# A change to a kernel

A Trainium2 kernel in raw Bass. Each change is traced through the code before it is run; then its result is given, and at the end why.

## The inputs

From the reference program:

~~~python
kernel_name = 'mk_cond_seq_d2_seqx_r8_4e9589'
~~~

The reference program's inputs, by name, type and shape:

~~~text
x: float32 [16, 128, 144]
cond_1152: float32 [16, 144]
L0_cond_w_adaln: float32 [144, 864]
L0_cond_b_adaln: float32 [864]
L0_cond_w_qkv: float32 [144, 432]
L0_cond_b_qkv: float32 [432]
L0_cond_w_proj: float32 [144, 144]
L0_cond_b_proj: float32 [144]
L0_cond_w_gate: float32 [144, 4]
L0_cond_w1: float32 [4, 144, 576]
L0_cond_b1: float32 [4, 576]
L0_cond_w2: float32 [4, 576, 144]
L0_cond_b2: float32 [4, 144]
L1_cond_ln1_w: float32 [144]
L1_cond_ln1_b: float32 [144]
L1_cond_wq: float32 [144, 144]
L1_cond_wk: float32 [144, 144]
L1_cond_wv: float32 [144, 144]
L1_cond_wo: float32 [144, 144]
L1_cond_wo_b: float32 [144]
L1_cond_ln2_w: float32 [144]
L1_cond_ln2_b: float32 [144]
L1_cond_fc1_w: float32 [144, 576]
L1_cond_fc1_b: float32 [576]
L1_cond_fc2_w: float32 [576, 144]
L1_cond_fc2_b: float32 [144]
L1_cond_ada_w: float32 [144, 864]
L1_cond_ada_b: float32 [864]
~~~

## The kernel

This version passes the check below. Parts that the changes do not touch are left out, as marked.

~~~python
from contextlib import ExitStack
import concourse.bass as bass
from concourse import mybir
ALU = mybir.AluOpType
ACT = mybir.ActivationFunctionType
AX = mybir.AxisListType
F32 = mybir.dt.float32
F32R = mybir.dt.float32r
BF16 = mybir.dt.bfloat16
P = 128
BATCH, SEQ, C = 16, 128, 144
HEADS, HD = 16, 9
EXPERTS, HID = 4, 576
SCALE = HD ** -0.5
EPS = (1e-6, 1e-5)
CM = P
CR = C - CM
SLOT = 32
NS = P // SLOT
G = 4
NG = BATCH // G
GT = G * SEQ
PAIRS = 2
HP = HEADS // PAIRS
HB = HP // 2
LEAD = 4
RING = 5
NP = PAIRS * BATCH
GP = PAIRS * G
OW = HD + 1
PARTS = 3
SROWS = PARTS * PARTS * HD
MROWS = SROWS + 2
CT = HD * HEADS
ROWS8 = 8 * HEADS
VW = 32
MT0 = EXPERTS * HID // P
MT1 = 5
MSET = (0, 1, 3, 4)
def build(nc, x, cond, w_adaln, b_adaln, w_qkv, b_qkv, w_proj, b_proj, w_gate, w1, b1, w2, b2,
          ln1_w, ln1_b, wq, wk, wv, wo, wo_b, ln2_w, ln2_b, fc1_w, fc1_b, fc2_w, fc2_b,
          ada_w, ada_b, out):
    qk_dram = nc.dram_tensor("qk_scratch", [2 * NG, 2, G, PARTS, CT, SEQ], BF16).ap()
    gate_dram = nc.dram_tensor("gate_scratch", [2, 2, BATCH, C], F32).ap()
    with ExitStack() as ctx:
        def sb(name, shape, dt=F32):
            return ctx.enter_context(nc.sbuf_tensor(name, shape, dt))
        def sem(name):
            return ctx.enter_context(nc.semaphore(name))
        s_pair = ctx.enter_context(nc.psum_tensor("s_pair", [P, 1024], F32))
        st_pair = ctx.enter_context(nc.psum_tensor("st_pair", [P, 1024], F32))
        bank = [s_pair[:, 0:512], s_pair[:, 512:1024], st_pair[:, 0:512], st_pair[:, 512:1024]]
        bank += [ctx.enter_context(nc.psum_tensor(f"bank{i}", [P, 512], F32))[:, :] for i in range(4, 8)]
        O_BANK, PREP, SMALL = (4, 5), bank[6], bank[7]
        REST_BANK = {0: bank[3], 1: bank[1], 3 * NG + 1: bank[1], 3 * NG + 2: bank[1], 3 * NG + 3: bank[1]}
        HALF = 3 * C
        MOD_BANK = (bank[0][:, 0:P], PREP[:, 0:P])
        MODT_BANK = ((bank[1], bank[4]), (bank[2], SMALL))
        QK_BANK = ((PREP, bank[1], bank[2]), (PREP, bank[4], bank[5]), (PREP,) * 3, (PREP,) * 3,
                   (PREP, bank[1], bank[2]), (PREP, bank[2], bank[3]), (PREP,) * 3, (PREP,) * 3)
        V_BANK = ((bank[3], SMALL),) + ((PREP, PREP),) * 3 + ((PREP, bank[3]),) + ((PREP, PREP),) * 3
        DOWN_BANK = bank[4], bank[5], SMALL
        xs = sb("xs", [P, BATCH * C])
        ident = sb("ident", [P, P])
        identb = sb("identb", [P, P], BF16)
        stats = sb("stats", [P, G, 6])
        msum, mdif, sq2, mean, vdif, vown = [sb(n, [P, G]) for n in
                                             "msum mdif sq2 mean vdif vown".split()]
        rstd = sb("rstd", [P, G])
        var_eps = sb("var_eps", [P, G])
        minus_half = sb("minus_half", [P, G])
        xn = sb("xn", [P, G, CM])
        xr = sb("xr", [P, G, NS, SLOT])
        h32 = sb("h32", [P, GT])
        hhi = sb("hhi", [P, GT], F32R)
        hlo = sb("hlo", [P, GT], F32R)
        r32 = sb("r32", [P, GT])
        hR = sb("hR", [P, GT], F32R)
        a_main = sb("a_main", [P, 4, BATCH])
        b_main = sb("b_main", [P, 4, BATCH])
        a_rest = sb("a_rest", [P, 4, BATCH])
        b_rest = sb("b_rest", [P, 4, BATCH])
        mask = sb("mask", [P, 2])
        low_slots = sb("low_slots", [P, 1])
        lnm = sb("lnm", [P, 4])
        lnr = sb("lnr", [P, 4])
        c_nat = sb("c_nat", [BATCH, C + 1])
        cT = sb("cT", [P, BATCH])
        cTr = sb("cTr", [CR + 1, BATCH])
        mod_sb = sb("mod_sb", [BATCH, 2, HALF])
        c_tmp = mod_sb[:, 0, :]
        g_att = sb("g_att", [P, G, C])
        g_mlp = sb("g_mlp", [P, G, C])
        sq = [sb(f"sq{l}", [P, 3 * C]) for l in range(2)]
        sqr = [sb(f"sqr{l}", [P, 3 * C]) for l in range(2)]
        bw = sb("bw", [P, EXPERTS, C])
        wqk_hi = [sb(f"wqk_hi{l}", [P, 2 * C], F32R) for l in range(2)]
        wqk_lo = [sb(f"wqk_lo{l}", [P, 2 * C], F32R) for l in range(2)]
        wqk_r = [sb(f"wqk_r{l}", [P, 2 * C], F32R) for l in range(2)]
        wv_r = [sb(f"wv_r{l}", [P, C], F32R) for l in range(2)]
        wo_m = [sb(f"wo_m{l}", [P, C]) for l in range(2)]
        wo_r = [sb(f"wo_r{l}", [P, C]) for l in range(2)]
        N0, N1 = EXPERTS * HID, HID
        w1_hi = sb("w1_hi", [P, N0], F32R)
        w1_lo = sb("w1_lo", [P, N0], F32R)
        w1_r = sb("w1_r", [P, N0], F32R)
        f1_hi = sb("f1_hi", [P, N1], F32R)
        f1_lo = sb("f1_lo", [P, N1], F32R)
# ... lines 109 to 113 left out
        wg_r = sb("wg_r", [P, EXPERTS], F32R)
        w2_sb = sb("w2_sb", [P, EXPERTS * MT1, C])
        f2_sb = sb("f2_sb", [P, MT1, C])
        b2_sb = sb("b2_sb", [P, EXPERTS, C])
        hid = sb("hid", [P, MT0 * GT])
        hid4 = sb("hid4", [P, GT])
        NA = 6 * C
        ada_m = [hid[:, (2 * l) * NA:(2 * l + 1) * NA] for l in range(2)]
        ada_r = [hid[0:CR + 1, (2 * l + 1) * NA:(2 * l + 2) * NA] for l in range(2)]
        o = 4 * NA
        s1 = hid[:, o:o + N0]
        s1r = hid[:, o + N0:o + 2 * N0]
        o += 2 * N0
        sf = hid[:, o:o + N1]
        sfr = hid[:, o + N1:o + 2 * N1]
        parts = sb("parts", [P, 3, G, PARTS, SEQ], BF16)
        resid = sb("resid", [P, GT])
        QA = sb("QA", [P, G, HEADS, SEQ], BF16)
        KA = sb("KA", [P, G, HEADS, SEQ], BF16)
        HQ = HEADS * SEQ // 2
        fifth = [hid[:, i * HQ:(i + 1) * HQ].bitcast(BF16).rearrange("p (h t) -> p h t", h=HEADS)
                 for i in range(2)]
        QAs = [QA[:, j, :, :] for j in range(G)] + [fifth[0]]
        KAs = [KA[:, j, :, :] for j in range(G)] + [fifth[1]]
        V = sb("V", [P, 2 * G, HEADS, OW])
# ... lines 139 to 146 left out
        first_resid = (resid, osb, pr[:, 1, 0:GT])
        later_resid = (resid, hid[:, 2 * HQ:2 * HQ + GT], hid[:, 2 * HQ + GT:2 * HQ + 2 * GT])
        rinv = sb("rinv", [P, HEADS])
        an = sb("an", [P, 2 * P])
# ... lines 151 to 167 left out
        names = """rest_zero ld_x0 ld_x ld_c ld_ada0 ld_ada1 ld_ln ld_qkv0 ld_qkv1 ld_wo ld_s1 ld_w1 ld_f1 ld_w2
# ... lines 169 to 172 left out
            proj_mm att_t x_att g_att_ld0 g_att_ld1 g_mlp_ld gate_x cw_b mix_s mod_read
            gl_mm gl_c lg_T gate_s gate_e cw_s b2_s w1_mm gelu w2_mm acc_s acc_g x_mlp
            f1_mm f1_gelu f2_mm f2_t st_out""".split()
        s = {n: sem(n) for n in names}
        qk_ld = [sem(f"qk_ld{j}") for j in range(RING)]
        half_ld = [sem(f"half_ld{h}") for h in range(PAIRS)]
        def need(eng, name, value):
            if isinstance(value, int) and value <= 0:
                return
            eng.wait_ge(s[name], value)
        def xt(t):
            return xs[:, t * C:(t + 1) * C]
        def prep_order(L, p):
            a0 = NG * L
# ... lines 187 to 268 left out
            if p in (NP - 3, NP - 1):
                late.append(("UP_PE", (L, 0, (p - NP + 3) // 2)))
            return pre, first, mid, late, post
        def attention_step(L, p):
            B0, P0 = BATCH * L, NP * L
# ... lines 274 to 311 left out
        UP_EARLY = 5
        def prologue(L):
            if L == 1:
                return
            yield "STATS", 1
            for t in range(PARTS):
# ... lines 318 to 362 left out
        def mlp_order(L, g):
# ... lines 364 to 367 left out
            if g > 0:
                yield "G_MLP", NG * L + g
            tiles = MT0 if L == 0 else MT1
            for m in range(tiles):
                if L == 0 and m == 4:
# ... lines 373 to 405 left out
            if L == 1:
                between = {0: [("APPLY", (n + 2, (0, 1)))] if ahead else [],
                           1: [("SPLIT_R", n + 1)] if more else [],
                           2: [("APPLY", (n + 2, (2, 3)))] if ahead else []}
            elif g < NG - 2:
                between = {0: [("STATS", n + 2)], 2: [("MOMENTS", n + 2)], 4: [("APPLY", (n + 2, (0, 1)))],
                           6: [("APPLY", (n + 2, (2, 3)))]}
            elif g == NG - 2:
                between = {0: [("QK", (a, t)) for t in range(3)]
                           + [("PART_R", (a, 0)), ("PART_B", (a, 0)), ("STORE", (a, 0))],
# ... lines 416 to 431 left out
        def program():
            for L in range(2):
                yield from prologue(L)
                for p in range(-LEAD if L == 0 else 0, NP):
                    yield from attention_step(L, p)
                yield from attention_end(L)
                for g in range(NG):
                    yield from mlp_order(L, g)
        def rows(t):
            return P if t > 0 else 2 * HEADS
        def by_batch(tile, n):
            return tile[0:n, :].rearrange("c (j t) -> c j t", j=G)
        def resid_of(a, t):
            return (first_resid if a % NG < 2 else later_resid)[t]
        def slot_of(B):
            return B % BATCH % RING
        def uses_of_slot(B):
            in_layer = (BATCH - 1 - slot_of(B)) // RING + 1
            return B // BATCH * in_layer + B % BATCH // RING + (0 if slot_of(B) == 0 else 1)
        def max_landed(B):
            if B % BATCH == 0:
                return "m_first", 16 * (B // BATCH + 1)
            return "m_ld", 16 * (B - B // BATCH)
        def last_in_slot(B):
            b = B % BATCH
            if b >= RING:
                return B - RING
            return -1 if B < BATCH else max(n for n in range(BATCH) if n % RING == b)
        def phase(n):
            if n in (2 * NG - 1, 2 * NG):
                return (2, 0) if n == 2 * NG - 1 else (1, NG - 1)
            return n // NG, n % NG
        def place(ph, g):
            n = NG * ph + g
            return 4 * NG - 1 - n if n in (2 * NG - 1, 2 * NG) else n
        def values_before(n):
            ph, g = phase(n)
            if ph % 2 == 0:
                return 2 * (NG * (ph // 2) + g)
            return 2 * NG * (ph // 2 + 1) + (2 if n == 2 * NG else 0)
        def need_inputs_used(eng, n):
            ph, g = phase(n - 1)
            need(eng, "v_mm", values_before(n))
            if n > 0 and ph % 2:
                need(eng, *(("w1_mm", MT0 * (g + 1)) if ph == 1 else ("f1_mm", MT1 * (g + 1))))
        def split_by_pool(n):
            ph, g = phase(n)
            return ph % 2 == 0 and g > 1
        def piece(k):
            return slice(k * HID, (k + 1) * HID)
        WPIECES = 10
        NADA = 16 * 3
        QK_LOADS = 16 * (1 + PARTS)
        NW2 = 16 * (2 * EXPERTS + 4)
        NLN = 16 * (4 + 4 * NS)
        NQKV = (16 * (1 + 2 * NS), 16 * (3 + 3 * NS))
        block = ctx.enter_context(nc.Block())
        @block.sync
        def _(sp):
# ... lines 491 to 494 left out
            def load_ada(L, w, b):
                done = s[f"ld_ada{L}"]
                sp.dma_start(ada_m[L], w[0:CM, :]).then_inc(done, 16)
                sp.dma_start(ada_r[L][0:CR, :], w[CM:C, :]).then_inc(done, 16)
                sp.dma_start(ada_r[L][CR:CR + 1, :], b.unsqueeze(0)).then_inc(done, 16)
# ... lines 500 to 531 left out
            def late_loads():
                for i, v in enumerate((ln1_w, ln1_b, ln2_w, ln2_b)):
# ... lines 534 to 538 left out
                    if odd:
                        sp.dma_start(w2_sb[half:P, m, :], w2[i, 0:half, :]).then_inc(s["ld_w2"], 16)
                    else:
                        sp.dma_start(w2_sb[0:half, m + 4, :], w2[i, 4 * P:HID, :]).then_inc(s["ld_w2"], 16)
                    yield
                    sp.dma_start(lnm[:, i:i + 1], v[0:CM].unsqueeze(1)).then_inc(s["ld_ln"], 16)
# ... lines 545 to 566 left out
            def store_parts(a, t):
                sp.wait_ge(s["part_c"], 3 * a + t + 1)
                if t > 0:
                    sp.dma_start(qk_dram[a, t - 1, 0, :, 0:ROWS8, :].rearrange("p c t -> c p t"),
                                 parts[0:ROWS8, t, 0, :, :]).then_inc(s["scr_w"], 16)
                    return
                for which in range(2):
                    sp.dma_start(qk_dram[a, which, :, :, ROWS8:CT, :].rearrange("j p c t -> c (j p) t"),
                                 parts[which * HEADS:(which + 1) * HEADS, t, :, :, :]
                                 .rearrange("c j p t -> c (j p) t")).then_inc(s["scr_w"], 16)
            def store_rest(a, t):
                sp.wait_ge(s["part_c"], 3 * a + t + 1)
                sp.dma_start(qk_dram[a, t - 1, 1:, :, 0:ROWS8, :].rearrange("j p c t -> c (j p) t"),
                             parts[0:ROWS8, t, 1:, :, :].rearrange("c j p t -> c (j p) t")
                             ).then_inc(s["scr_rest"], 16)
# ... lines 582 to 606 left out
            def load_half(h):
                need(sp, "scr_w", 64)
                rows3, heads = PARTS * HD, slice(HP * h, HP * (h + 1))
                sp.dma_start(QAs[0][0:SROWS, heads, :],
                             qk_dram[0, 0, 0].rearrange("p (d h) t -> (p d) h t", h=HEADS)[:, heads, :]
                             .rearrange("r h t -> r (h t)").unsqueeze(1)
                             .to_broadcast([rows3, PARTS, HP * SEQ])).then_inc(half_ld[h], 16)
                for p in range(PARTS):
                    r = p * rows3
                    sp.dma_start(KAs[0][r:r + rows3, heads, :].rearrange("p h t -> p (h t)"),
                                 qk_dram[0, 1, 0].rearrange("b (d h) t -> d b h t", h=HEADS)[:, :, heads, :]
                                 .rearrange("d b h t -> d b (h t)")).then_inc(half_ld[h], 16)
            def store_max(B):
                sp.wait_ge(s["mt_c"], B + 1)
                sp.dma_start(QAs[slot_of(B)][SROWS:MROWS, :, :], mT[:, :]).then_inc(s["m_ld"], 16)
            def load_gate_att(a, half):
                L, t = a // NG, G * (a % NG) + 2 * half
                need(sp, "x_att", G * (a - 1) + 2 * half + 2)
                if a % NG == 0 and half == 0:
                    sp.wait_ge(s["gate_st"], 16 * (L + 1))
                sp.dma_start(g_att[:, 2 * half:2 * half + 2, :],
                             gate_dram[L, 0, t:t + 2, :].partition_broadcast(P)).then_inc(s[f"g_att_ld{half}"], 16)
            def load_gate_mlp(m):
                L, t = m // NG, G * (m % NG)
                need(sp, "x_mlp", G * m)
                sp.dma_start(g_mlp[:, :, :],
                             gate_dram[L, 1, t:t + G, :].partition_broadcast(P)).then_inc(s["g_mlp_ld"], 16)
            def store_gates(L):
                sp.wait_ge(s["gate_c"], 2 * L + 2)
                sp.dma_start(gate_dram[L].rearrange("w b c -> b w c"),
                             mod_sb[:, :, 2 * C:]).then_inc(s["gate_st"], 16)
            def store_out(g):
                for t, n in ((G * g, G),) if g < NG - 1 else ((G * g, G - 1), (BATCH - 1, 1)):
                    sp.wait_ge(s["x_mlp"], BATCH + t + n)
                    sp.dma_start(out.rearrange("b p c -> p b c")[:, t:t + n, :],
                                 xs[:, t * C:(t + n) * C].rearrange("p (b c) -> p b c", c=C)).then_inc(s["st_out"], 16)
# ... lines 643 to 667 left out
        def _(pool):
# ... lines 669 to 684 left out
            def inverse_deviation(n):
                pool.wait_ge(s["aggr_s"], n + 1)
                gp.tensor_tensor(rstd[:, :], var_eps[:, :], minus_half[:, :],
                                 ALU.pow).then_inc(s["rstd_s"], 1)
            def main_split(n):
                pool.wait_ge(s["h_hi"], n + 1)
                gp.tensor_tensor(hlo[:, :], h32[:, :], hhi[:, :].bitcast(F32), ALU.subtract).then_inc(s["h_lo"], 1)
                pool.wait_ge(s["h_lo"], n + 1)
            def rest_split(n):
                pool.wait_ge(s["r_hi"], n + 1)
                half = slice(2 * SLOT, P)
                gp.tensor_tensor(hR[half, :], r32[half, :], hR[half, :].bitcast(F32),
                                 ALU.subtract).then_inc(s["h_ready"], 1)
                pool.wait_ge(s["h_ready"], n + 1)
            def part_c(a, t):
                n = rows(t)
                pool.wait_ge(s["part_b"], 3 * a + t + 1)
                gp.tensor_tensor(parts[0:n, t, :, 2, :], by_batch(resid_of(a, t), n), parts[0:n, t, :, 1, :],
                                 ALU.subtract).then_inc(s["part_c"], 1)
                pool.wait_ge(s["part_c"], 3 * a + t + 1)
            def max_split(B):
                pool.wait_ge(s["max_s"], PAIRS * (B + 1))
                need(pool, "mt_mm", B)
                gp.tensor_copy(mp[:, 0, :], mx[:, :]).then_inc(s["msplit"], 1)
                pool.wait_ge(s["msplit"], 2 * B + 1)
                gp.tensor_tensor(mp[:, 1, :], mx[:, :], mp[:, 0, :], ALU.subtract).then_inc(s["msplit"], 1)
                pool.wait_ge(s["msplit"], 2 * B + 2)
            def residual_sum(B):
                t = B % BATCH
                pool.wait_ge(s["att_t"], B + 1)
                need(pool, "x_mlp", B // BATCH * BATCH)
                gp.tensor_tensor(xt(t), xt(t), tmp[:, :], ALU.add).then_inc(s["x_att"], 1)
                pool.wait_ge(s["x_att"], B + 1)
            def expert_bias(g):
                if g == 0:
                    pool.wait_ge(s["ld_w2"], NW2)
                for j in range(G):
# ... lines 722 to 732 left out
                    pool.wait_ge(s["b2_s"], 3 * t + 2)
                    need(pool, "acc_s", 4 * (t - G) + 1)
                    gp.tensor_tensor(bias4[:, j, :], bw2[:, 0, :], bw2[:, 1, :],
                                     ALU.add).then_inc(s["b2_s"], 1)
# ... lines 737 to 739 left out
            gp.memset(beat[:, :, :, :], 0.0)
            gp.memset(w2_sb[:, MT1 - 1:MT1 + 1, :], 0.0)
            gp.memset(w2_sb[:, 3 * MT1 - 1:3 * MT1 + 1, :], 0.0)
            gp.memset(mp_pad[:, :], 0.0)
            gp.memset(an[:, CM:2 * P], 0.0).then_inc(s["padded"], 1)
# ... lines 745 to 763 left out
        def _(act):
            sc = nc.scalar
            def h_main(n):
                ph, g = phase(n)
                need(act, "v_mm", values_before(n))
                need(act, "h_ready", n)
                if g == 0:
                    act.wait_ge(s["mod_read"], ph + 1)
                need(act, "T_done", 2 * n + 1)
                for j in range(G):
                    t = G * g + j
                    last = sc.activation(h32[:, j * SEQ:(j + 1) * SEQ], PREP[:, j * SEQ:(j + 1) * SEQ],
                                         ACT.Identity, bias=b_main[:, ph, t:t + 1], scale=a_main[:, ph, t:t + 1])
                last.then_inc(s["h_main"], 1)
            def h_rest(n):
                ph, g = phase(n)
                need(act, "T_done", 2 * n + 2)
                src = REST_BANK.get(n, PREP)
                for j in range(G):
                    t = G * g + j
                    last = sc.activation(r32[:, j * SEQ:(j + 1) * SEQ], src[:, j * SEQ:(j + 1) * SEQ],
                                         ACT.Identity, bias=b_rest[:, ph, t:t + 1], scale=a_rest[:, ph, t:t + 1])
                last.then_inc(s["h_rest"], 1)
            def h_round(n):
                need_inputs_used(act, n)
                act.wait_ge(s["h_main"], n + 1)
                sc.copy(hhi[:, :], h32[:, :]).then_inc(s["h_hi"], 1)
            def rest_round(n):
                act.wait_ge(s["h_rest"], n + 1)
                sc.copy(hR[:, :], r32[:, :]).then_inc(s["r_hi"], 1)
            def part_a(a, t, src):
                n = rows(t)
                if t < 2:
                    need(act, *(("scr_w", 64 * a) if t == 0 else ("scr_rest", 32 * a)))
                act.wait_ge(s["qk_mm"], 3 * a + t + 1)
                sc.copy(parts[0:n, t, :, 0, :], by_batch(src, n)).then_inc(s["part_a"], 1)
            def part_b(a, t):
                n = rows(t)
                act.wait_ge(s["part_r"], 3 * a + t + 1)
                sc.copy(parts[0:n, t, :, 1, :], by_batch(resid_of(a, t), n)).then_inc(s["part_b"], 1)
            def v_out(a, k, src):
                act.wait_ge(s["v_mm"], 2 * a + k + 1)
                if a == 0 and k == 0:
                    act.wait_ge(s["pooled"], 4)
                need(act, "pv_mm", GP * (a - 2) + PAIRS * 2 * (k + 1))
                b = G * (a % 2) + 2 * k
                sc.copy(V[:, b:b + 2, :, 0:HD].rearrange("p j h d -> p (j h) d"),
                        src[:, 0:2 * C].rearrange("p (h d) -> p h d", d=HD)).then_inc(s["v_ready"], 1)
            def m_out(B):
                act.wait_ge(s["mt_mm"], B + 1)
                need(act, *max_landed(B - 1))
                sc.copy(mT[:, :], SMALL[0:2 * HEADS, 0:SEQ // 2].bitcast(BF16)).then_inc(s["mt_c"], 1)
            def store_first_max(B):
                act.wait_ge(s["mt_c"], B + 1)
                sc.dma_start(QAs[slot_of(B)][SROWS:MROWS, :, :], mT[:, :]).then_inc(s["m_first"], 16)
            def exp_pair(Pn):
                act.wait_ge(s["st_mm"], Pn + 1)
                need(act, "pv_mm", Pn - 1)
                if Pn == NP:
                    act.wait_ge(s["acc_s"], 4 * BATCH)
                if Pn % NP == 1:
                    act.wait_ge(s["part_c"], 3 * NG * (Pn // NP) + 6)
                sc.activation(pr[:, Pn % 2, :], st_pair[:, :], ACT.Exp, scale=SCALE).then_inc(s["exp_s"], 1)
            def o_out(B):
                need(act, "pv_mm", PAIRS * (B + 1))
                need(act, "o_T", B)
                if B % BATCH == 0:
                    act.wait_ge(s["part_c"], 3 * NG * (B // BATCH) + 6)
                sc.copy(osb[:, :], bank[O_BANK[B % 2]][:, :]).then_inc(s["o_ev"], 1)
            def a_out(B):
                o_bank = bank[O_BANK[B % 2]]
                need(act, "a_T", B + 1)
                need(act, "proj_mm", B)
                sc.copy(aT[:, :], o_bank[:, 0:2 * SEQ]).then_inc(s["a_c"], 1)
            def mod_out(L, half):
                act.wait_ge(s["mod_mm"], 2 * L + half + 1)
                need(act, "gate_st", 16 * L)
                sc.copy(mod_sb[:, half, :], MODT_BANK[L][half][0:BATCH, 0:HALF]).then_inc(s["gate_c"], 1)
            def round_weights(k):
                if k == 0:
# ... lines 844 to 846 left out
                if k < 4:
                    last = sc.copy(w1_hi[:, piece(k)], s1[:, piece(k)])
                elif k < 8:
                    last = sc.copy(w1_r[:, piece(k - 4)], s1r[:, piece(k - 4)])
                elif k == 8:
                    act.wait_ge(s["ld_f1"], 16 * (1 + 2 * NS))
                    sc.copy(f1_hi[:, :], sf)
# ... lines 854 to 858 left out
            def gelu(L, g, m):
                if L == 0:
# ... lines 861 to 865 left out
                    act.wait_ge(s["w1_mm"], MT0 * g + m + 1)
                    sc.activation(hid[:, m * GT:(m + 1) * GT], bank[m % 4][:, :],
                                  ACT.Gelu_apprx_tanh).then_inc(s["gelu"], 1)
                    return
                if m == 0:
                    need(act, "w2_mm", 8 * NG)
                    need(act, "f2_mm", G * g)
                act.wait_ge(s["f1_mm"], MT1 * g + m + 1)
                n = P if m < 4 else HID - 4 * P
                dst = hid[:, m * GT:(m + 1) * GT] if m < 4 else hid4[0:n, :]
                sc.activation(dst, bank[m % 4][0:n, :], ACT.Gelu).then_inc(s["f1_gelu"], 1)
            def logits_out(g):
                act.wait_ge(s["gl_mm"], g + 1)
                need(act, "lg_T", g)
                sc.copy(lgT[:, :], SMALL[0:EXPERTS, :]).then_inc(s["gl_c"], 1)
            act.wait_ge(s["ld_c"], 16)
            sc.activation(c_tmp[:, C:2 * C], c_nat[:, 0:C], ACT.Exp, scale=-1.0).then_inc(s["silu"], 1)
            act.wait_ge(s["zeroed"], 1)
            for dst in (s1r, sfr):
                for c in range(0, dst.shape[1], 3 * C):
                    n = min(3 * C, dst.shape[1] - c)
                    last = sc.copy(dst[:, c:c + n], sqr[1][:, 0:n])
            last.then_inc(s["rest_zero"], 1)
            act.wait_ge(s["cond_T"], 1)
# ... lines 890 to 933 left out
        def _(dve):
            v = nc.vector
            done = [0]
            def step(ins):
                done[0] += 1
                ins.then_inc(s["mod_done"], 1)
                dve.wait_ge(s["mod_done"], done[0])
            def weights(L):
                dve.wait_ge(s["ld_qkv%d" % L], NQKV[L])
                need(dve, "part_c", 3 * NG * L)
                need(dve, "o_T", BATCH * L)
                for src, dst in ((sq[L], wp32), (sqr[L], wr32)):
                    sv = src[:, 0:2 * C].rearrange("p (w h d) -> p w d h", w=2, d=HD)
                    for w in range(2):
                        v.tensor_copy(dst[:, w * ROWS8:(w + 1) * ROWS8].rearrange("p (d h) -> p d h", d=8),
                                      sv[:, w, 0:8, :])
                    last = v.tensor_copy(dst[:, 2 * ROWS8:2 * C].rearrange("p (w h) -> p w h", w=2),
                                         sv[:, :, 8, :])
                step(last)
# ... lines 953 to 958 left out
            def value_weights(L):
                step(v.tensor_copy(wv_r[L][:, :], sqr[L][:, 2 * C:3 * C]))
                v.scalar_tensor_tensor(wv_r[L][:, :], wv_r[L][:, :].bitcast(F32), low_slots[:, 0:1],
                                       sqr[L][:, 2 * C:3 * C], ALU.mult,
                                       ALU.add).then_inc(s["v_weights"], 1)
                dve.wait_ge(s["v_weights"], L + 1)
            def first_rest(n):
                dve.wait_ge(s["T_done"], 2 * n + 2)
                need(dve, "h_ready", n)
                src = REST_BANK[n]
                for j in range(G):
                    t = G * n + j
                    last = v.tensor_scalar(r32[:, j * SEQ:(j + 1) * SEQ], src[:, j * SEQ:(j + 1) * SEQ],
                                           a_rest[:, 0, t:t + 1], b_rest[:, 0, t:t + 1], ALU.mult, ALU.add)
                last.then_inc(s["h_rest"], 1)
            def first_part_c(a, t):
                dve.wait_ge(s["part_b"], 3 * a + t + 1)
                dve.wait_ge(s["part_c"], 3 * a + t)
                v.tensor_tensor(parts[:, t, :, 2, :], by_batch(resid_of(a, t), P), parts[:, t, :, 1, :],
                                ALU.subtract).then_inc(s["part_c"], 1)
# ... lines 979 to 996 left out
            def split_weights(k):
                if k < 4:
                    dve.wait_ge(s["wsplit"], k + 1)
                    last = v.tensor_tensor(w1_lo[:, piece(k)], s1[:, piece(k)], w1_hi[:, piece(k)].bitcast(F32),
                                           ALU.subtract)
                elif k < 8:
                    dve.wait_ge(s["wsplit"], k + 1)
                    rest = w1_r[:, piece(k - 4)]
                    last = v.scalar_tensor_tensor(rest, rest.bitcast(F32), low_slots[:, 0:1],
                                                  s1r[:, piece(k - 4)], ALU.mult, ALU.add)
                elif k == 8:
                    dve.wait_ge(s["wsplit"], 9)
                    v.tensor_tensor(wg_lo[:, :], sg[:, :], wg_hi[:, :].bitcast(F32), ALU.subtract)
# ... lines 1010 to 1017 left out
            def batch_stats(n):
                ph, g = phase(n)
                if ph == 0:
                    dve.wait_ge(s["ld_x0" if g == 0 else "ld_x"], 16)
                elif ph == 2:
                    need(dve, "x_mlp", G * g + G)
                else:
                    need(dve, "x_att", BATCH * (ph // 2) + G * g + G)
                need(dve, "sums_s", n)
                for j in range(G):
                    last = v.bn_stats(stats[:, j, :], xt(G * g + j))
                last.then_inc(s["stats_s"], 1)
# ... lines 1030 to 1057 left out
            def main_split(n):
                dve.wait_ge(s["h_hi"], n + 1)
                v.tensor_tensor(hlo[:, :], h32[:, :], hhi[:, :].bitcast(F32), ALU.subtract).then_inc(s["h_lo"], 1)
            def rest_split(n):
                dve.wait_ge(s["r_hi"], n + 1)
                half = slice(2 * SLOT, P)
                v.tensor_tensor(hR[half, :], r32[half, :], hR[half, :].bitcast(F32),
                                ALU.subtract).then_inc(s["h_ready"], 1)
            def part_r(a, t, src):
                n = rows(t)
                dve.wait_ge(s["part_a"], 3 * a + t + 1)
                if a % NG == 0 and t > 0:
                    need(dve, *(("o_T", BATCH * (a // NG)) if t == 1 else ("pv_mm", NP * (a // NG))))
                else:
                    need(dve, "part_c", 3 * (a - 1) + t + 1)
                v.tensor_tensor(by_batch(resid_of(a, t), n), by_batch(src, n), parts[0:n, t, :, 0, :],
                                ALU.subtract).then_inc(s["part_r"], 1)
            def row_max(Pn):
                B, h = Pn // PAIRS, Pn % PAIRS
                dve.wait_ge(s["s_mm"], Pn + 1)
                if h == 0:
                    need(dve, "msplit", 2 * B)
                src = st_pair if Pn in (1, 3) else s_pair
                v.tensor_reduce(mx[:, HP * h:HP * (h + 1)], src[:, :].rearrange("p (h k) -> p h k", k=SEQ),
                                AX.X, ALU.max).then_inc(s["max_s"], 1)
            def normalise(B):
                o_bank = bank[O_BANK[B % 2]]
                need(dve, "o_T", B + 1)
                ov = o_bank[:, :].rearrange("p (h w) -> p h w", w=SLOT)
                v.reciprocal(rinv[:, :], ov[:, :, HD]).then_inc(s["rinv_s"], 1)
                dve.wait_ge(s["rinv_s"], B + 1)
                need(dve, "a_T", B)
                v.tensor_tensor(an[:, 0:C].rearrange("p (h d) -> p h d", d=HD), ov[:, :, 0:HD],
                                rinv[:, :].unsqueeze(2).to_broadcast([P, HEADS, HD]),
                                ALU.mult).then_inc(s["an_s"], 1)
                dve.wait_ge(s["an_s"], B + 1)
            def attention_residual(B):
                a, j = B // G, B % G
                dve.wait_ge(s["proj_mm"], B + 1)
                need(dve, "x_att", B)
                if j % 2 == 0:
                    need(dve, f"g_att_ld{j // 2}", 16 * (a + 1))
                v.tensor_tensor(tmp[:, :], bank[O_BANK[B % 2]][:, 0:C], g_att[:, j, :],
                                ALU.mult).then_inc(s["att_t"], 1)
            def gating(g):
                n = 4 * g
                need(dve, "lg_T", g + 1)
                need(dve, "cw_b", g)
                v.tensor_copy(lg[:, :, :].rearrange("p j e -> p (j e)"),
                              SMALL[:, 0:G * EXPERTS]).then_inc(s["gate_s"], 1)
                dve.wait_ge(s["gate_s"], n + 1)
                v.tensor_reduce(lmax[:, :], lg[:, :, :], AX.X, ALU.max)
                for e in range(EXPERTS):
                    for lo, hi, op in ((0, e, ALU.is_gt), (e + 1, EXPERTS, ALU.is_ge)):
                        if lo < hi:
                            last = v.tensor_tensor(beat[:, e, :, lo:hi],
                                                   lg[:, :, e:e + 1].to_broadcast([P, G, hi - lo]),
                                                   lg[:, :, lo:hi], op)
                last.then_inc(s["gate_s"], 1)
                dve.wait_ge(s["gate_s"], n + 2)
                v.tensor_tensor(dl[:, :, :], lg[:, :, :],
                                lmax[:, :].unsqueeze(2).to_broadcast([P, G, EXPERTS]),
                                ALU.subtract).then_inc(s["gate_e"], 1)
                v.tensor_reduce(cnt[:, :, :], beat[:, :, :, :].rearrange("p b j e -> p j e b"),
                                AX.X, ALU.add).then_inc(s["gate_s"], 1)
                dve.wait_ge(s["gate_s"], n + 3)
                v.tensor_scalar(sel[:, :, :], cnt[:, :, :], 1.5, None, ALU.is_lt).then_inc(s["gate_s"], 1)
                dve.wait_ge(s["gate_s"], n + 4)
            def mixing(g):
                dve.wait_ge(s["gate_x"], g + 1)
                v.tensor_tensor(es[:, :, :], ex[:, :, :], sel[:, :, :], ALU.mult).then_inc(s["cw_b"], 1)
                dve.wait_ge(s["cw_b"], g + 1)
                v.tensor_reduce(den[:, :], es[:, :, :], AX.X, ALU.add).then_inc(s["mix_s"], 1)
                dve.wait_ge(s["mix_s"], 2 * g + 1)
                v.reciprocal(rden[:, :], den[:, :]).then_inc(s["mix_s"], 1)
                dve.wait_ge(s["mix_s"], 2 * g + 2)
                need(dve, "b2_s", 12 * g)
                v.tensor_tensor(cw[:, :, :], es[:, :, :],
                                rden[:, :].unsqueeze(2).to_broadcast([P, G, EXPERTS]),
                                ALU.mult).then_inc(s["cw_s"], 1)
            def experts_residual(g, j, pair):
                t = G * g + j
                if j == 0 and pair == 0:
                    dve.wait_ge(s["cw_s"], g + 1)
                    need(dve, "g_mlp_ld", 16 * (g + 1))
                if pair == 0:
                    dve.wait_ge(s["b2_s"], 3 * t + 3)
                for e in (2 * pair, 2 * pair + 1):
                    if e % 2 == 0:
                        dve.wait_ge(s["w2_mm"], 2 * t + e // 2 + 1)
                    need(dve, "acc_s", 4 * t + e)
                    src = bank[O_BANK[e // 2]][:, (e % 2) * C:(e % 2 + 1) * C]
                    v.scalar_tensor_tensor(acc[:, :], src, cw[:, j, e:e + 1],
                                           bias4[:, j, :] if e == 0 else acc[:, :],
                                           ALU.mult, ALU.add).then_inc(s["acc_s"], 1)
                if pair == 0:
                    return
                dve.wait_ge(s["acc_s"], 4 * t + 4)
                if t == 0:
                    dve.wait_ge(s["x_att"], BATCH)
                v.tensor_tensor(tmp[:, :], acc[:, :], g_mlp[:, j, :], ALU.mult).then_inc(s["acc_g"], 1)
                dve.wait_ge(s["acc_g"], t + 1)
                v.tensor_tensor(xt(t), xt(t), tmp[:, :], ALU.add).then_inc(s["x_mlp"], 1)
            def mlp_residual(g, j):
                t = G * g + j
                if j == 0:
                    need(dve, "g_mlp_ld", 16 * (NG + g + 1))
                need(dve, *(("x_att", 2 * BATCH) if isinstance(t, int) and t == 0
                            else ("x_mlp", BATCH + t)))
                dve.wait_ge(s["f2_mm"], t + 1)
                v.tensor_tensor(tmp[:, :], DOWN_BANK[t % 3][:, 0:C], g_mlp[:, j, :],
                                ALU.mult).then_inc(s["f2_t"], 1)
                dve.wait_ge(s["f2_t"], t + 1)
                v.tensor_tensor(xt(t), xt(t), tmp[:, :], ALU.add).then_inc(s["x_mlp"], 1)
            def setup():
                v.memset(sqr[0][:, :], 0.0)
                v.memset(wo_r[0][:, :], 0.0)
                v.memset(wo_r[1][:, :], 0.0)
                v.memset(sqr[1][:, :], 0.0).then_inc(s["zeroed"], 1)
                v.memset(c_nat[:, C:C + 1], 1.0)
                v.memset(hid4[64:65, :], 1.0)
                for i in O_BANK:
                    v.memset(bank[i], 0.0)
                v.memset(low_slots[:, :], 0.0)
                step(v.memset(mask[:, :], 0.0))
                for k in range(NS):
                    if k % 2:
                        v.memset(low_slots[SLOT * k:SLOT * (k + 1), :], -1.0)
                    v.memset(mask[SLOT * k:SLOT * k + CR, 0:1], 1.0)
                    v.memset(mask[SLOT * k:SLOT * k + CR + 1, 1:2], 1.0)
                dve.wait_ge(s["silu"], 1)
                step(v.tensor_scalar(c_tmp[:, 0:C], c_tmp[:, C:2 * C], 1.0, None, ALU.add))
                step(v.reciprocal(c_tmp[:, 2 * C:3 * C], c_tmp[:, 0:C]))
                v.tensor_tensor(c_nat[:, 0:C], c_nat[:, 0:C], c_tmp[:, 2 * C:3 * C],
                                ALU.mult).then_inc(s["silu"], 1)
                batch_stats(0)
                moments(0)
# ... lines 1195 to 1244 left out
        def _(pe):
            te = nc.tensor
            def transposes(n, rest):
                if rest and n == 1:
                    pe.wait_ge(s["part_r"], 2)
                elif rest and n in REST_BANK:
                    need(pe, "f1_gelu", MT1 * (n - 3 * NG - 1) + 2 if n > 0 else 0)
                elif rest:
                    need(pe, "h_main", n + 1)
                else:
# ... lines 1255 to 1258 left out
                    need(pe, "normed", 4 * (n + 1))
                dst = REST_BANK.get(n, PREP) if rest else PREP
                for j in range(G):
                    src = xr[:, j, :, :].rearrange("p s c -> p (s c)") if rest else xn[:, j, :]
                    last = te.transpose(dst[:, j * SEQ:(j + 1) * SEQ], src, ident[:, :])
                last.then_inc(s["T_done"], 1)
            def product(dst, hi, lo, rest, cols, first_of=None):
                if first_of is not None:
                    pe.wait_ge(s["h_hi"], first_of + 1)
                te.matmul(dst, lo[:, cols], hhi[:, :], start=True, stop=False)
                te.matmul(dst, hi[:, cols], hhi[:, :], start=False, stop=False)
                if first_of is not None:
                    pe.wait_ge(s["h_lo"], first_of + 1)
                te.matmul(dst, hi[:, cols], hlo[:, :], start=False, stop=False)
                if first_of is not None:
                    pe.wait_ge(s["h_ready"], first_of + 1)
                return te.matmul(dst, rest[:, cols], hR[:, :], start=False, stop=True)
            def qk(a, t):
                L, dst = a // NG, QK_BANK[a][t]
                if t == 0:
                    pe.wait_ge(s["qk_weights"], L + 1)
# ... lines 1280 to 1284 left out
                if a % NG > 1:
                    need(pe, "part_r", 3 * a + t)
                cols = slice((t - 1) * ROWS8, t * ROWS8) if t > 0 else slice(2 * ROWS8, 2 * C)
                product(dst[0:rows(t), :], wqk_hi[L], wqk_lo[L], wqk_r[L], cols,
                        place(2 * L, a % NG) if t == 0 else None).then_inc(s["qk_mm"], 1)
            def values(a, k):
                L, dst = a // NG, V_BANK[a][k]
                need(pe, "part_r", 3 * a + (1 if a % NG < 2 else 3))
                if k == 0:
# ... lines 1294 to 1296 left out
                for c in range(2):
                    j = 2 * k + c
                    tok = slice(j * SEQ, (j + 1) * SEQ)
                    te.matmul(dst[:, c * C:(c + 1) * C], h32[:, tok], sq[L][:, 2 * C:3 * C], start=True, stop=False)
                    last = te.matmul(dst[:, c * C:(c + 1) * C], hR[:, tok], wv_r[L][:, :], start=False, stop=True)
                last.then_inc(s["v_mm"], 1)
            def scores(Pn):
# ... lines 1304 to 1312 left out
                if B == 0:
                    pe.wait_ge(half_ld[h], QK_LOADS)
                elif h == 0:
                    pe.wait_ge(qk_ld[k], QK_LOADS * uses_of_slot(B))
                dst = st_pair if Pn in (1, 3) else s_pair
                if Pn == 1:
                    pe.wait_ge(s["gate_c"], 3)
                    pe.wait_ge(s["v_ready"], 2)
                for i in range(HP):
                    last = te.matmul(dst[:, i * SEQ:(i + 1) * SEQ],
                                     QAs[k][0:SROWS, HP * h + i, :], KAs[k][0:SROWS, HP * h + i, :],
                                     start=True, stop=True)
                last.then_inc(s["s_mm"], 1)
            def scores_T(Pn):
# ... lines 1327 to 1341 left out
                for i in range(HP):
                    last = te.matmul(st_pair[:, i * SEQ:(i + 1) * SEQ],
                                     KAs[k][0:MROWS, HP * h + i, :], QAs[k][0:MROWS, HP * h + i, :],
                                     start=True, stop=True)
                last.then_inc(s["st_mm"], 1)
            def weigh(Pn):
# ... lines 1348 to 1350 left out
                if h == 0:
                    need(pe, "att_t", B - 1)
                    if B == BATCH:
                        pe.wait_ge(s["acc_s"], 4 * BATCH)
                    pe.wait_ge(s["v_ready"], 2 * a + j // 2 + 1)
                    if B % BATCH == 0:
                        need(pe, "part_r", 3 * a + 6)
                for i in range(HP):
                    c, q = i % NS, PAIRS * h + i // NS
                    last = te.matmul(bank[O_BANK[B % 2]][SLOT * c:SLOT * c + OW, q * SEQ:(q + 1) * SEQ],
                                     V[:, G * (a % 2) + j, HP * h + i, :], pr[:, Pn % 2, i * SEQ:(i + 1) * SEQ],
                                     start=True, stop=True)
                last.then_inc(s["pv_mm"], 1)
            def out_T(B):
                o_bank = bank[O_BANK[B % 2]]
                pe.wait_ge(s["o_ev"], B + 1)
                for q in range(4):
                    last = te.transpose(o_bank[:, q * SEQ:(q + 1) * SEQ], osb[:, q * SEQ:(q + 1) * SEQ],
                                        ident[:, :])
                last.then_inc(s["o_T"], 1)
            def max_T(B):
                pe.wait_ge(s["msplit"], 2 * B + 2)
                need(pe, "mt_c", B)
                if B % BATCH == 0:
                    need(pe, *(("gate_c", 4) if B == 0 else ("gate_s", 4 * NG)))
                te.transpose(SMALL[:, 0:SEQ // 2].bitcast(BF16), mp_pad[:, :],
                             identb[:, :]).then_inc(s["mt_mm"], 1)
            def att_T(B):
                o_bank = bank[O_BANK[B % 2]]
                pe.wait_ge(s["an_s"], B + 1)
                te.transpose(o_bank[:, 0:SEQ], an[:, 0:CM], ident[:, :])
                te.transpose(o_bank[:, SEQ:2 * SEQ], an[:, CM:2 * P], ident[:, :]).then_inc(s["a_T"], 1)
            def project(B):
                L, o_bank = B // BATCH, bank[O_BANK[B % 2]]
                if B == 0:
                    need(pe, "ld_wo", 16 * 6)
                pe.wait_ge(s["a_c"], B + 1)
                te.matmul(o_bank[:, 0:C], aT[:, SEQ:2 * SEQ], wo_r[L][:, :], start=True, stop=False)
                te.matmul(o_bank[:, 0:C], aT[:, 0:SEQ], wo_m[L][:, :], start=False,
                          stop=True).then_inc(s["proj_mm"], 1)
            def modulation(L, half):
                if half == 0:
                    pe.wait_ge(s[f"ld_ada{L}"], NADA)
                if L == 1:
                    need(pe, *(("part_r", 3) if half == 0 else ("v_ready", 2)))
                dst, cols = MODT_BANK[L][half][0:BATCH, 0:HALF], slice(half * HALF, (half + 1) * HALF)
                te.matmul(dst, cT[:, :], ada_m[L][:, cols], start=True, stop=False)
                te.matmul(dst, cTr[:, :], ada_r[L][:, cols], start=False, stop=True).then_inc(s["mod_mm"], 1)
            def modulation_T(L, half):
                pe.wait_ge(s["gate_c"], 2 * L + half + 1)
                if L == 1:
                    pe.wait_ge(s["h_rest"], NG + 1)
                bk, eye = MOD_BANK[L], ident[0:BATCH, 0:BATCH]
                for i in (2 * half, 2 * half + 1):
                    at = MSET[i] % 3 * C
                    te.transpose(bk[:, 16 * i:16 * i + 16], mod_sb[:, half, at:at + CM], eye)
                    rest = mod_sb[:, half, at + CM:at + CM + SLOT]
                    for n in range(NS):
                        last = te.matmul(bk[SLOT * n:SLOT * (n + 1), 64 + 16 * i:80 + 16 * i], rest, eye,
                                         start=True, stop=True)
                last.then_inc(s["mod_T"], 1)
            def setup():
                pe.wait_ge(s["pooled"], 2)
                pe.wait_ge(s["silu"], 2)
                te.transpose(SMALL[:, 0:BATCH], c_nat[:, 0:CM], ident[0:BATCH, 0:BATCH])
                te.transpose(SMALL[0:CR + 1, BATCH:2 * BATCH], c_nat[:, CM:C + 1],
                             ident[0:BATCH, 0:BATCH]).then_inc(s["cond_T"], 1)
                pe.wait_ge(s["cond_c"], 1)
                modulation(0, 0)
                modulation_T(0, 0)
                transposes(0, False)
                transposes(0, True)
                modulation(0, 1)
            def up(L, g, m):
                count, done, tiles = ("w1_mm", "gelu", MT0) if L == 0 else ("f1_mm", "f1_gelu", MT1)
                if m == 0:
                    if L == 0 and g == NG - 1:
                        pe.wait_ge(s["part_r"], 3 * NG + 3)
                        pe.wait_ge(s["v_ready"], 2 * NG + 2)
                    need(pe, "split_s", WPIECES)
                    need(pe, "max_s", NP * (L + 1))
                if m == 2:
                    need(pe, "exp_s", NP * (L + 1))
                need(pe, done, tiles * g + (m - 3 if m >= 4 else 0))
                n = P if L == 0 or m < 4 else HID - 4 * P
                hi, lo, rest = (w1_hi, w1_lo, w1_r) if L == 0 else (f1_hi, f1_lo, f1_r)
                last = product(bank[m % 4][0:n, :], hi, lo, rest, slice(m * P, m * P + n),
                               place(2 * L + 1, g) if m == 0 else None)
                last.then_inc(s[count], 1)
            def logits(g):
                need(pe, "mt_c", BATCH)
                need(pe, "gate_s", 4 * g)
                product(SMALL[0:EXPERTS, :], wg_hi, wg_lo, wg_r, slice(0, EXPERTS)).then_inc(s["gl_mm"], 1)
            def logits_T(g):
                pe.wait_ge(s["gl_c"], g + 1)
                for j in range(G):
                    last = te.transpose(SMALL[:, j * EXPERTS:(j + 1) * EXPERTS],
                                        lgT[:, j * SEQ:(j + 1) * SEQ], ident[0:EXPERTS, 0:EXPERTS])
                last.then_inc(s["lg_T"], 1)
            def down_experts(g, j, pair):
                t = G * g + j
                if t == 0 and pair == 0:
                    pe.wait_ge(s["ld_w2"], NW2)
                    need(pe, "att_t", BATCH)
                tok = slice(j * SEQ, (j + 1) * SEQ)
                if j == 0:
                    need(pe, "gelu", MT0 * g + MT0 // 2 * (pair + 1))
                need(pe, "acc_s", 4 * t - 2 + 2 * pair)
                for e in (2 * pair, 2 * pair + 1):
                    dst = bank[O_BANK[pair]][:, (e % 2) * C:(e % 2 + 1) * C]
                    for i in range(MT1):
                        at = (e * HID // P + i) * GT + j * SEQ
                        last = te.matmul(dst, hid[:, at:at + SEQ], w2_sb[:, MT1 * e + i, :],
                                         start=(i == 0), stop=(i == MT1 - 1))
                last.then_inc(s["w2_mm"], 1)
            def down(g, j):
                t = G * g + j
                if t == 0:
                    need(pe, "att_t", 2 * BATCH)
                if j == 0:
                    need(pe, "f1_gelu", MT1 * (g + 1))
                need(pe, "f2_t", t - 2)
                if t == 2:
                    need(pe, "mt_c", 2 * BATCH)
                dst = DOWN_BANK[t % 3][:, 0:C]
                for m in range(MT1):
                    n = P if m < 4 else HID - 4 * P + 1
                    src = hid[:, m * GT + j * SEQ:m * GT + (j + 1) * SEQ] if m < 4 \
                        else hid4[0:n, j * SEQ:(j + 1) * SEQ]
                    last = te.matmul(dst, src, f2_sb[0:n, m, :], start=(m == 0), stop=(m == MT1 - 1))
                last.then_inc(s["f2_mm"], 1)
            setup()
            for what, i in program():
                if what == "H_MAIN":
                    transposes(i, False)
                if what == "H_REST":
                    transposes(i, True)
                if what == "QK":
                    qk(*i)
                if what == "V":
                    values(*i)
                if what == "MAX":
                    scores(i)
                if what == "MAX_T":
                    max_T(i)
                if what == "SCORE":
                    scores_T(i)
                if what == "PV":
                    weigh(i)
                if what == "OUT_T":
                    out_T(i)
                if what == "ATT_T":
                    att_T(i)
                if what == "PROJ":
                    project(i)
                if what == "MOD":
                    modulation(*i)
                if what == "MODT":
# ... lines 1509 to 1521 left out
_INS = ["x", "cond_1152",
# ... lines 1523 to 1527 left out
def kernel(**inputs):
# ... lines 1529 to 1533 left out
    for name in _INS:
        a = np.ascontiguousarray(inputs[name])
        arrays[f"in_{name}"] = a
        args.append(nc.dram_tensor(f"in_{name}", a.shape, mybir.dt.from_np(a.dtype),
                                   kind="ExternalInput").ap())
    out = nc.dram_tensor("out", (BATCH, SEQ, C), F32, kind="ExternalOutput").ap()
    build(nc, *args, out)
    return run_bass_kernel_spmd(nc, [arrays], core_ids=[0]).results[0]["out"]
~~~

## The check

Each version is built for the chip and then run in the instruction-level simulator with its race detector on. The run must end, and the outputs must be finite and agree with the reference within bounds. A version can fail by a data race, a semaphore race, a deadlock, NaN or inf, wrong values, a read of memory that it has not written, or a refusal by the build. The simulator fills memory that was never written with NaN and refuses most reads of bytes that still belong to an earlier tile.

## Change 1, to the kernel above

~~~diff
--- before.py
+++ after.py
@@ -1146,7 +1146,7 @@
                     if e % 2 == 0:
                         dve.wait_ge(s["w2_mm"], 2 * t + e // 2 + 1)
                     need(dve, "acc_s", 4 * t + e)
-                    src = bank[O_BANK[e // 2]][:, (e % 2) * C:(e % 2 + 1) * C]
+                    src = bank[O_BANK[e % 2]][:, pair * (P + P):pair * (P + P) + C]
                     v.scalar_tensor_tensor(acc[:, :], src, cw[:, j, e:e + 1],
                                            bias4[:, j, :] if e == 0 else acc[:, :],
                                            ALU.mult, ALU.add).then_inc(s["acc_s"], 1)
@@ -1457,10 +1457,12 @@
                     need(pe, "gelu", MT0 * g + MT0 // 2 * (pair + 1))
                 need(pe, "acc_s", 4 * t - 2 + 2 * pair)
                 for e in (2 * pair, 2 * pair + 1):
-                    dst = bank[O_BANK[pair]][:, (e % 2) * C:(e % 2 + 1) * C]
+                    dst = bank[O_BANK[e % 2]][:, pair * (P + P):pair * (P + P) + C]
                     for i in range(MT1):
                         at = (e * HID // P + i) * GT + j * SEQ
-                        last = te.matmul(dst, hid[:, at:at + SEQ], w2_sb[:, MT1 * e + i, :],
+                        shared = MT1 - 1 if e % 2 == 0 else 0
+                        k = slice(0, P) if i != shared else slice(e % 2 * (P // 2), (e % 2 + 1) * (P // 2))
+                        last = te.matmul(dst, hid[k, at:at + SEQ], w2_sb[k, MT1 * e + i, :],
                                          start=(i == 0), stop=(i == MT1 - 1))
                 last.then_inc(s["w2_mm"], 1)
             def down(g, j):
~~~

### Trace

1. The diff, in order.
 - `experts_residual`: the VectorE source moves from `bank[O_BANK[e // 2]]`, columns `(e % 2) * C`, to `bank[O_BANK[e % 2]]`, columns `pair * 256` for 144 columns.
 - `down_experts`, destination: the same remapping for TensorE. O_BANK is (4, 5).
 - `down_experts`, operands: `hid` and `w2_sb` are cut to a partition slice `k`. It has 64 rows for one tile `i` per expert and 128 rows otherwise.
 - No semaphore, wait or increment changes.

2. Do writer and reader agree on addresses? Experts 0, 1, 2, 3 go to bank 4 columns 0:144, bank 5 columns 0:144, bank 4 columns 256:400 and bank 5 columns 256:400. Both sides use the same formula. Column 400 is below 512, so each output stays in one 2 KiB bank.

3. Do the half slices keep every product? HID/P is 4.5, so the first tiles are 0, 4, 9 and 13. Expert 0 uses tiles 0..4 and owns rows 0:64 of tile 4. Expert 1 uses tiles 4..8 and owns rows 64:128 of tile 4. The code picks `i = 4`, rows 0:64 for even experts and `i = 0`, rows 64:128 for odd ones. The loads shown use `w2_sb[half:P, m, :]` for odd experts and `w2_sb[0:half, m + 4, :]` for even ones. The memsets over blocks 4:6 and 14:16 zeroed the other halves, so the dropped products were zeros. The definition of `half` is left out, but 576 - 512 = 64 fixes the height of the load. Values are preserved.

4. Are the 64-row operands legal? `hid` and `w2_sb` both start at partition 0 or both at 64, and each slice has 64 rows. The Trainium skill's TensorE page allows row positions at 0/32/64/96 matching the operand starts. The shapes agree.

5. Can the two row tiles collide with each other? Expert 0, `i = 4` uses rows 0:64 and is followed by expert 1, `i = 0` on rows 64:128. These are different row tiles and may overlap in time, but they write banks 4 and 5. Their neighbours `i = 3` and `i = 1` use all rows. This pair closes because the banks differ.

6. Does a later `start=True` destroy an open group? Expert 2 begins in bank 4 after expert 0's five matmuls have been issued, and MATMULs complete in order. Only bits are cleared, not data. Expert 0's finished sum survives.

7. Is TensorE kept off a bank while VectorE reads it? The PE wait is `need(pe, "acc_s", 4 * t - 2 + 2 * pair)`.
 - t = 0, pair 0: value -2, no wait. Experts 0 and 1 write banks 4 and 5, and `w2_mm` becomes 1.
 - t = 0, pair 1: value 0, no wait from it. At j = 0 there is also the `gelu` wait of 18, which says nothing about VectorE. Expert 2 may write bank 4, columns 256:400.
 - VectorE at t = 0, e = 0 needs `w2_mm` 1, then reads bank 4, columns 0:144. That read can overlap expert 2's write in the same bank and all four quadrants.

8. A middle trip, t = 5 (g = 1, j = 1). Pair 0 waits for `acc_s` 18, meaning token 4's experts 0 and 1 are consumed. VectorE may then be reading token 4's expert 2 from bank 4 while PE writes token 5's expert 0 into bank 4. Pair 1 waits for 20, which finishes token 4 only; token 5's expert 0 read of bank 4, released by `w2_mm` 11, is again unordered with expert 2's write. For the last token, t = 15, pair 0 waits for 58 and pair 1 for 60, with the same gaps.

9. Did the old mapping have this overlap? There, pair 0 owned bank 4 and pair 1 owned bank 5, so 4t-2 freed bank 4 and 4t freed bank 5 exactly. The new mapping puts both pairs in both banks, while the counts still describe one bank per pair.

10. Could disjoint columns save it? The bytes do not overlap, but the PSUM page says TensorE writing and VectorE reading one bank × quadrant collide even at disjoint columns. `mlp_order` is partly left out, so what lies between the two calls is unseen; the printed waits of `down_experts` do not order them, for j > 0 in particular.

11. Weighing: addresses, zeros, operand legality and row-tile pairing all hold. The unordered PE write and VectorE read of banks 4 and 5 arise from the first token on. The forecast is a PSUM bank conflict reported as a data race, ahead of any value error; the remaining doubt is whether unseen ordering separates them.

Verdict before the run: it fails with a data race (chance of passing: 12 in 100).

### Result

The version failed with a data race.

~~~text
PsumBankConflict: PSUM bank conflict (core 0): DVE READ(bank4) and the earlier PE WRITE(bank4) both use PSUM bank 4, partitions 0-31, and nothing orders them: the earlier instruction is PE instruction #1184 and engine DVE is only synchronized with PE instructions through #1180.
Prior Instruction I-5433 :  PE Matmult out=[dt.float32@bank4_set+256:[[512, 128], [1, 144]]] in=[dt.float32@w2_sb_set+1872:[[2880, 128], [1, 144]], dt.float32@hid_set+6144:[[9216, 128], [1, 128]]] start_tensor_calc=False stop_tensor_calc=False tile_size=(128, 128) tile_position=(0, 0) 
Current Instruction I-2885 : DVE TensorScalarPtr wait:S[w2_mm]>=1 out=[dt.float32@aT_set:[[256, 128], [1, 144]]] in=[dt.float32@bank4_set:[[512, 128], [1, 144]], dt.float32@cw_set:[[16, 128], [1, 1]], dt.float32@pr_set:[[2048, 128], [1, 144]]] op0=AluOpType.mult reverse0=False op1=AluOpType.add reverse1=False apply_transpose=False is_tensor_scalar_addr=False is_scalar_tensor_tensor=True is_tensor_tensor_scan=False negate_second_output=False  update:S[acc_s]++1
~~~

## Trying a fix

Step 7 found this fault: the reader's `w2_mm` wait of 1 releases token 0's bank 4 read, while expert 2's PE write at `bank4_set+256`, instruction #1184, starts on a count of 0. DVE is synchronized only through #1180. Each pair must wait for every earlier read.

~~~diff
--- before.py
+++ after.py
@@ -1456,5 +1456,5 @@
                 if j == 0:
                     need(pe, "gelu", MT0 * g + MT0 // 2 * (pair + 1))
-                need(pe, "acc_s", 4 * t - 2 + 2 * pair)
+                need(pe, "acc_s", 4 * t + 2 * pair)
                 for e in (2 * pair, 2 * pair + 1):
                     dst = bank[O_BANK[e % 2]][:, pair * (P + P):pair * (P + P) + C]
~~~

Pair 1 now waits for `acc_s` 4t + 2 and pair 0 of the next token for 4t + 4, so no read of bank 4 or 5 is open when TensorE writes there. The new risk is a deadlock: `mlp_order` is partly left out, and VectorE could have work queued before pair 0's accumulation that needs a later TensorE step. Adjacent calls are likely, so passing is favoured. Chance of passing: 80 in 100.

The patched version passed the check.

The run confirms that waits of 4t and 4t + 2 close the conflict and that no deadlock follows; the patched version was not run on a chip. The single wait stands ahead of the whole pair and so orders more than each expert needs. In pair 1, expert 2 needs only `acc_s` 4t + 1, and only expert 3 needs 4t + 2. In pair 0, expert 0 needs only 4t - 1, and only expert 1 needs 4t. The patch cures the fault and gives up TensorE's overlap with the preceding pair's reads. "Adjacent calls are likely" was a guess at left-out lines.

## Why change 1 failed

The rule is the PSUM page's: TensorE writes and VectorE reads must be ordered by bank × quadrant, not by column. Before the change each pair owned a bank, so the same waits covered its reads. On a chip, an overlap raises `PSUM_COLLISION` and mostly returns wrong data to the reader, by the same page; not run.

The trace in hindsight. The forecast was right, and step 7 decided it. Steps 9 and 10 hold too: they gave why the counts no longer fit and why disjoint columns do not save it. The doubt in steps 10 and 11, whether unseen `mlp_order` lines separate the two calls, is settled for token 0: nothing ordered them. The message does not show the middle trip of step 8 or token 15. The failing run does not settle the half-slice values of step 3; the patched version keeps those slices for all tokens and passes.

To carry over. When a change moves matmul outputs to other PSUM banks, recount for each bank which earlier VectorE read every PE wait covers, because a wait sized for one bank per pair leaves a bank shared by both pairs unguarded even at disjoint columns.
